# Reworked first layer norm, edge-lookup placement and DMA scheduling in the two-layer graph kernel

A Trainium2 kernel in raw Bass, reviewed for correctness before it was run.

## The reference

~~~python
import numpy as np
import jax
import jax.numpy as jnp
def _softmax(x, axis=-1):
    return jax.nn.softmax(x, axis=axis)
def _gelu(x):
    return jax.nn.gelu(x, approximate=True)
def _silu(x):
    return jax.nn.silu(x)
def _sigmoid(x):
    return jax.nn.sigmoid(x)
def _layernorm(x, axis=-1, eps=1e-05):
    m = jnp.mean(x, axis=axis, keepdims=True)
    v = jnp.var(x, axis=axis, keepdims=True)
    return (x - m) / jnp.sqrt(v + eps)
def _scatter_add(tgt, idx, src, axis=0):
    return tgt.at[idx].add(src)
def _segment_sum(src, seg, n):
    return jax.ops.segment_sum(src, seg, n)
kernel_name = 'mk_adj_resnorm_d2_adj_r2_546a28'
def setup_inputs(seed: int=0):
    np.random.seed(seed)
    _w = jnp.asarray
    def _rec_inputs():
        import jax
        import jax.numpy as jnp
        _gk = jax.random.key(seed)
        x = -0.0004776 + 1.001 * jax.random.normal(jax.random.fold_in(_gk, 1), (1354, 512), jnp.float32)
        _a = jax.random.bernoulli(jax.random.fold_in(_gk, 2), 0.00295421, (1354, 1354))
        _a = jnp.logical_or(_a, jnp.eye(1354, dtype=bool))
        _af = _a.astype(jnp.float32)
        adj = _af
        return (x, adj)
    x, adj = _rec_inputs()
    def _L0_gnn_setup():
        import jax, jax.numpy as jnp
        import numpy as np
        N, H, E, HEADS = (1500, 512, 10000, 8)
        DK = H // HEADS
        key = jax.random.key(seed)
        k1, k2, k3, k4 = jax.random.split(key, 4)
        inst_feature = jax.random.normal(k1, (N, H), dtype=jnp.float32)
        rel_pair_index = jax.random.randint(k2, (E, 2), 0, N, dtype=jnp.int64)
        agg = jnp.zeros((N, N), dtype=jnp.float32)
        agg = agg.at[rel_pair_index[:, 0], rel_pair_index[:, 1]].set(1.0)
        agg = agg.at[jnp.arange(N), jnp.arange(N)].set(1.0)
        std = float(np.sqrt(2.0 / (H + DK)))
        Wq = jax.random.normal(k3, (H, H), dtype=jnp.float32) * std
        Wk = jax.random.normal(k4, (H, H), dtype=jnp.float32) * std
        bq = jnp.zeros((H,), dtype=jnp.float32)
        bk = jnp.zeros((H,), dtype=jnp.float32)
        return {'inst_feature': inst_feature, 'aggregator_matrix': agg, 'rel_pair_index': rel_pair_index, 'Wq': Wq, 'bq': bq, 'Wk': Wk, 'bk': bk}
    _L0_gnn_all = _L0_gnn_setup()
    _L0_gnn_in = {k: v for k, v in _L0_gnn_all.items() if k in ('rel_pair_index', 'Wq', 'bq', 'Wk', 'bk')}
    del _L0_gnn_all
    def _L1_gnn_setup():
        import jax, jax.numpy as jnp
        import numpy as np
        N = 4096
        IN_FEATURES = 512
        OUT_FEATURES = 512
        key = jax.random.key(seed)
        k_x, k_adj, k_w, k_b = jax.random.split(key, 4)
        x = jax.random.normal(k_x, (N, IN_FEATURES), dtype=jnp.float32)
        adj = jax.random.uniform(k_adj, (N, N), dtype=jnp.float32)
        stdv = 1.0 / np.sqrt(OUT_FEATURES)
        weight = jax.random.uniform(k_w, (IN_FEATURES, OUT_FEATURES), dtype=jnp.float32, minval=-stdv, maxval=stdv)
        bias = jax.random.uniform(k_b, (OUT_FEATURES,), dtype=jnp.float32, minval=-stdv, maxval=stdv)
        return {'x': x, 'adj': adj, 'weight': weight, 'bias': bias}
    _L1_gnn_all = _L1_gnn_setup()
    _L1_gnn_in = {k: v for k, v in _L1_gnn_all.items() if k in ('weight', 'bias')}
    del _L1_gnn_all
    return {'x': x, 'adj': adj, 'L0_gnn_rel_pair_index': _L0_gnn_in['rel_pair_index'], 'L0_gnn_Wq': _L0_gnn_in['Wq'], 'L0_gnn_bq': _L0_gnn_in['bq'], 'L0_gnn_Wk': _L0_gnn_in['Wk'], 'L0_gnn_bk': _L0_gnn_in['bk'], 'L1_gnn_weight': _L1_gnn_in['weight'], 'L1_gnn_bias': _L1_gnn_in['bias']}
def reference(x, adj, L0_gnn_rel_pair_index, L0_gnn_Wq, L0_gnn_bq, L0_gnn_Wk, L0_gnn_bk, L1_gnn_weight, L1_gnn_bias):
    import jax
    import jax.numpy as jnp
    def _L0_gnn_ref(inst_feature, aggregator_matrix, rel_pair_index, Wq, bq, Wk, bk):
        import jax, jax.numpy as jnp
        import numpy as np
        N, H, E, HEADS = (1500, 512, 10000, 8)
        DK = H // HEADS
        n = inst_feature.shape[0]
        sub = rel_pair_index[:, 0]
        obj = rel_pair_index[:, 1]
        q = (inst_feature[sub] @ Wq.T + bq).reshape(-1, HEADS, DK)
        k = (inst_feature[obj] @ Wk.T + bk).reshape(-1, HEADS, DK)
        att = ((q * k).sum(-1) / np.sqrt(DK)).T.astype(inst_feature.dtype)
        scores = jnp.zeros((HEADS, n, n), dtype=inst_feature.dtype)
        scores = scores.at[:, sub, obj].set(att)
        mask = (1.0 - aggregator_matrix).astype(bool)
        scores = jnp.where(mask[None], -jnp.inf, scores)
        di = jnp.arange(n)
        scores = scores.at[:, di, di].set(1e-07)
        attn = jax.nn.softmax(scores, axis=2)
        aggregator_factor = attn.sum(axis=0) / HEADS
        return aggregator_factor @ inst_feature
    def _L1_gnn_ref(x, adj, weight, bias):
        import jax, jax.numpy as jnp
        import numpy as np
        N = 4096
        IN_FEATURES = 512
        OUT_FEATURES = 512
        support = jnp.matmul(x, weight)
        output = jnp.matmul(adj, support)
        return output + bias
    x = _layernorm(x + _L0_gnn_ref(x, adj, L0_gnn_rel_pair_index, L0_gnn_Wq, L0_gnn_bq, L0_gnn_Wk, L0_gnn_bk), axis=-1)
    x = _layernorm(x + _L1_gnn_ref(x, adj, L1_gnn_weight, L1_gnn_bias), axis=-1)
    return x
_drawn_inputs = setup_inputs
def setup_inputs(seed=0):
    import zlib
    import numpy as np
    out = dict(_drawn_inputs(seed))
    spreads = {'L0_gnn_bq': (0.0, 2.0), 'L0_gnn_bk': (0.0, 2.0)}
    factors = {'L0_gnn_Wq': 40.394, 'L0_gnn_Wk': 46.139, 'L1_gnn_bias': 3.95}
    for name, (base, spread) in spreads.items():
        noise = np.random.default_rng([zlib.crc32(name.encode()), seed]).standard_normal(out[name].shape)
        drawn = base * np.exp(spread * noise) if base else spread * noise
        out[name] = jnp.asarray(drawn.astype(out[name].dtype))
    for name, factor in factors.items():
        out[name] = (out[name] * factor).astype(out[name].dtype)
    return out
~~~

## The kernel before

This version passed the check below.

Parts that the change does not touch are left out, as marked.

~~~python
import numpy as np
import concourse.bass as bass
from concourse import mybir
from contextlib import ExitStack
N = 1354
H = 512
E = 10000
HEADS = 8
DK = H // HEADS
P = 128
T = (N + P - 1) // P
LAST = N - (T - 1) * P
NP = T * P
KF = H // P
EP = 125
EC = E // EP
SLOTS = 64
TOP = 8
LOOKED = 40
LEFT = EC - LOOKED
EB = 4
LOOKS = (LEFT + EB - 1) // EB
HOT_PARTS = 3
WORDS_BEFORE = {2: (2,), 3: (3, 4), 4: (5, 6), 5: (7,), 6: (8, 9), 7: (10,)}
FOLDS_AFTER = {0: (2,), 2: (3, 4), 3: (5, 6), 4: (7,), 5: (8, 9), 6: (10,)}
COEFS_AFTER = {1: (2, 3), 2: (3, 5), 3: (5, 7), 4: (7, 8), 5: (8, 10), 6: (10, 11)}
LOW_AFTER = {1: (0,), 2: (1,), 3: (2,), 4: (3, 4), 5: (5,), 6: (6,), 7: (7,), 8: (8,), 9: (9,)}
LOOKS_AFTER = {T - 4: range(0, 2), T - 3: range(2, 5), T - 2: range(5, 7)}
LOOKS_IN_SUMS = 7
LOOKS_IN_MIX = {1: 7, 3: 8, 5: 9}
BIAS_ROW = SLOTS - 1
EARLY = 3
SPANS = [(0, 512), (512, 1024), (1024, N)]
UNITS = KF * len(SPANS)
HALF = H // 2
BIASES = 2 * KF
OUTS = 6
STAGES = 3
RING = 8
YS = 4
GW = H + 2
XS = 64.0
WS = 256.0
TINY = float(np.float32(1e-7))
A0 = float(np.float32(np.exp(-1e-7)))
EPS = 1e-5
FAR = 4096.0
GONE = -1e30
def resnorm_graph(nc, x, adj, pairs, pairs_left, bq, bk, w1, b1, adj_t, wq_t, wk_t, adj_diag, out):
    f32, f16, i32 = mybir.dt.float32, mybir.dt.float16, mybir.dt.int32
    i16, u8 = mybir.dt.int16, mybir.dt.uint8
    ALU, ACT, AX = mybir.AluOpType, mybir.ActivationFunctionType, mybir.AxisListType
    width = [P] * (T - 1) + [LAST]
    with ExitStack() as ctx:
        def sb(name, shape, dt=f32):
            return ctx.enter_context(nc.sbuf_tensor(name, shape, dt))
        def sem(name):
            return ctx.enter_context(nc.semaphore(name))
        row_dram = nc.dram_tensor("row_dram", [LEFT * EP], f16, kind="Internal").ap()
        col_dram = nc.dram_tensor("col_dram", [LEFT * EP], u8, kind="Internal").ap()
        sums_dram = nc.dram_tensor("sums_dram", [NP, GW], f32, kind="Internal").ap()
        adjT_dram = nc.dram_tensor("adjT_dram", [NP, NP], f16, kind="Internal").ap()
        live_map = nc.dram_tensor("live_map", [N, N], f32, kind="Internal").ap()
# ... lines 64 to 145 left out
        EXTRA = SLOTS + 3
# ... lines 147 to 167 left out
        d_s = sb("d_s", [P, 24])
        tr = [ctx.enter_context(nc.psum_tensor(f"tr{i}", [P, 512], f32)) for i in range(3)]
        tr16 = [b[:, :].bitcast(f16) for b in tr]
        acc = [ctx.enter_context(nc.psum_tensor(f"acc{i}", [P, 512], f32)) for i in range(5)]
        WORD, PRE, TOT, MANY, CMP = 0, EC, EC + TOP, EC + 2 * TOP, EC + 2 * TOP + 4
        edges_loaded, left_loaded, w1_loaded, wq_loaded, wk_loaded, bias_loaded = map(sem, ("edges_loaded", "left_loaded", "w1_loaded", "wq_loaded", "wk_loaded", "bias_loaded"))
        x_loaded = [sem(f"x_loaded{i}") for i in range(T)]
        adj_loaded = [sem(f"adj_loaded{i}") for i in range(RING)]
        diag_loaded, counts_stored, idx_ready, edges_looked_up = map(sem, ("diag_loaded", "counts_stored", "idx_ready", "edges_looked_up"))
        row_stored, col_stored, row_spread, col_spread = map(sem, ("row_stored", "col_stored", "row_spread", "col_spread"))
        adjT_stored = [sem(f"adjT_stored{i}") for i in range(2)]
        y_stored = [sem(f"y_stored{i}") for i in range(YS)]
        pad_zeroed, consts, slot_consts, late_consts, bit_eye_ready = map(sem, ("pad_zeroed", "consts", "slot_consts", "late_consts", "bit_eye_ready"))
        dve_step, pool_step, edges_split = map(sem, ("dve_step", "pool_step", "edges_split"))
        x_hi, x_lo, w1_hi, w1_lo = map(sem, ("x_hi", "x_lo", "w1_hi", "w1_lo"))
        adj_cast, words_done, words_folded, table_ready = map(sem, ("adj_cast", "words_done", "words_folded", "table_ready"))
        hot_ready, looked, picked, selected = map(sem, ("hot_ready", "looked", "picked", "selected"))
        sums_done, coefs_ready = map(sem, ("sums_done", "coefs_ready"))
        y_ready, stats_ready, x1_ready, x1_hi, x1_lo = map(sem, ("y_ready", "stats_ready", "x1_ready", "x1_hi", "x1_lo"))
        mix_done, mix_hi, mix_lo, keys_ready, dots_done = map(sem, ("mix_done", "mix_hi", "mix_lo", "keys_ready", "dots_done"))
        moments_ready, root_ready, slot_moments, slot_root = map(sem, ("moments_ready", "root_ready", "slot_moments", "slot_root"))
        top_ready, top_found, flags_ready, numbered, onehot_ready, compacted = map(sem, ("top_ready", "top_found", "flags_ready", "numbered", "onehot_ready", "compacted"))
        count_ready = sem("count_ready")
        slot_idx_ready, xsub_in, xobj_in, gsub_in = map(sem, ("slot_idx_ready", "xsub_in", "xobj_in", "gsub_in"))
        spread_ready, subs_spread, same_ready = map(sem, ("spread_ready", "subs_spread", "same_ready"))
        xsub_T, xobj_T, xsT_ready, xoT_ready, q_done, k_done = map(sem, ("xsub_T", "xobj_T", "xsT_ready", "xoT_ready", "q_done", "k_done"))
        cols_in, scores_ready, scores_spread = map(sem, ("cols_in", "scores_ready", "scores_spread"))
        live_done, exps_in, exps_done, shares_ready, mixed = map(sem, ("live_done", "exps_in", "exps_done", "shares_ready", "mixed"))
        qk_read, change_ready, change_T, dT_hi, dT_lo = map(sem, ("qk_read", "change_ready", "change_T", "dT_hi", "dT_lo"))
        dS_done, right_hi, right_lo, low_ready = map(sem, ("dS_done", "right_hi", "right_lo", "low_ready"))
# ... lines 198 to 213 left out
        KEYS = 1
        KEY_TURNS = 5
        ROWS = KEYS + T * KEY_TURNS
        HEAD_TURNS = 4
        TAIL = 5 + HEADS * HEAD_TURNS
        ROW_TURNS = TAIL + 9
        HALVES = ROWS + T * ROW_TURNS
        MIX = HALVES + 1
        MIX_TURNS = 2
        FINISHED = MIX + KF * MIX_TURNS
        ROW_STEPS = 8 + HEADS * 11 + 3 + 3
# ... lines 225 to 227 left out
        def general_sp(sp):
# ... lines 229 to 239 left out
            sp.wait_ge(turn, FINISHED)
        def general_pool(pool):
            pool.wait_ge(map_idx_ready, 1)
            pool.wait_ge(map_zeroed, 16 * T)
            for c in range(EC):
                nc.gpsimd.indirect_dma_start(
                    out=live_flat, out_offset=bass.IndirectOffsetOnAxis(ap=ed_idx[0:EP, c:c + 1], axis=0),
                    in_=ones[0:EP, 0:1], in_offset=None, bounds_check=N * N - 1, oob_is_err=False).then_inc(map_marked, 16)
                pool.wait_ge(map_marked, 16 * (c + 1))
            pool.wait_ge(turn, FINISHED)
        def general_pe(pe, base):
            mm = nc.tensor.matmul
# ... lines 252 to 304 left out
        def general_act(act):
            A = nc.scalar
# ... lines 307 to 314 left out
            with act.Fori(0, T) as t:
# ... lines 316 to 333 left out
                act.wait_ge(turn, at + TAIL + 7)
                A.activation(d_x1, d_y, ACT.Identity, bias=d_st[:, 9:10], scale=d_st[:, 8:9]).then_inc(turn, 1)
            act.wait_ge(turn, FINISHED)
        def general_dve(dve):
            V = nc.vector
# ... lines 339 to 351 left out
            step(V.tensor_tensor(pos_all, pos_all, ed_lin[0:EP], ALU.add))
            V.tensor_copy(ed_idx[0:EP], pos_all).then_inc(map_idx_ready, 1)
            V.memset(d_adj, 0.0).then_inc(map_clear, 1)
            V.memset(d_live, 0.0).then_inc(turn, 1)
            dve.wait_ge(general_in, 16 * T)
            done = k
            with dve.Fori(0, T) as t:
                at = KEYS + t * KEY_TURNS
                dve.wait_ge(turn, at)
                V.tensor_copy(d_x, x32[:, bass.ds(t, 1), :].rearrange("p o h -> p (o h)")).then_inc(turn, 1)
            s = d_s
            with dve.Fori(0, T) as t:
# ... lines 364 to 412 left out
                dve.wait_ge(turn, at + TAIL + 8)
                V.tensor_copy(x_sb[:, bass.ds(t, 1), :].rearrange("p o h -> p (o h)"), d_x1).then_inc(turn, 1)
                assert k == ROW_STEPS, k
            with dve.Fori(0, T) as t:
# ... lines 417 to 437 left out
        def last_bank(half):
            return (out_bank(T - 1), tr[0])[half]
        def sum_bank(i):
            return (acc[0], acc[1], tr[2])[i % 3]
        def mix_bank(u):
            return acc[(2, 4, 0, 1)[u % 4]]
        def y4(t):
            return (y if t % 4 < 2 else xd)[:, t % 2, :]
        def edge_slice(n):
            return slice(n * EB * EP, min((n + 1) * EB, LEFT) * EP)
        @block.sync
        def _(sp):
# ... lines 450 to 454 left out
            def load_x(t):
                if t == T - 1:
                    sp.wait_ge(pad_zeroed, 1)
                sp.dma_start(x_sb[0:width[t], t, :], rows(x, t)).then_inc(x_loaded[t], 16)
            load_adj(0)
            for t in range(3):
                load_x(t)
            sp.dma_start(left_i, pairs_left).then_inc(left_loaded, 16)
            load_adj(1)
            for t in range(3, T):
                load_x(t)
            for t in range(2, T):
                load_adj(t)
            sp.wait_ge(edges_split, 2)
            sp.dma_start(row_dram.rearrange("(c p) -> c p", c=LEFT), row16[:]).then_inc(row_stored, 16)
            sp.dma_start(col_dram.rearrange("(c p) -> c p", c=LEFT), col8[:]).then_inc(col_stored, 16)
            sp.wait_ge(row_stored, 16)
            sp.dma_start(hot[:, :], row_dram.partition_broadcast(P)).then_inc(row_spread, 16)
            sp.wait_ge(col_stored, 16)
            sp.dma_start(cols[:, :], col_dram.partition_broadcast(P)).then_inc(col_spread, 16)
            sp.dma_start(bias_row[:, :], b1.rearrange("(o h) -> o h", o=1)).then_inc(bias_row_loaded, 16)
            for n, b in enumerate((bq, bk)):
                for k in range(KF):
                    sp.dma_start(bias_col[:, n, k:k + 1], b[k * P:(k + 1) * P].rearrange("(p o) -> p o", o=1)).then_inc(bias_loaded, 16)
            sp.wait_ge(adj_cast, T)
            sp.dma_start(w1_raw, w1.rearrange("(k p) o -> p k o", p=P)).then_inc(w1_loaded, 16)
            for k in range(T):
                if k >= 2:
                    sp.wait_ge(adjT_stored[k % 2], 16 * (k // 2))
                sp.dma_start(adjT_dram[k * P:(k + 1) * P, :], adjT[:, k, :]).then_inc(adjT_stored[k % 2], 16)
            sp.dma_start(wT[:, 0], wq_t.rearrange("(k p) o -> p k o", p=P)).then_inc(wq_loaded, 16)
            sp.dma_start(wT[:, 1], wk_t.rearrange("(k p) o -> p k o", p=P)).then_inc(wk_loaded, 16)
            sp.wait_ge(bias_split, 2)
            sp.dma_start(stackR[BIAS_ROW:BIAS_ROW + 1, :, :], bias_hl[:, :, :]).then_inc(biased, 16)
            with overflow(sp):
                general_sp(sp)
            for t in range(T):
                sp.wait_ge(z_normed, t + 1)
                if t == T - 1:
                    sp.wait_ge(z_half_normed, 1)
                sp.dma_start(rows(out, t), y4(t)[0:width[t]]).then_inc(out_stored[t % 4], 16)
            for b in range(4):
                sp.wait_ge(out_stored[b], 16 * len(range(b, T, 4)))
        @block.gpsimd
        def _(pool):
            nc.gpsimd.memset(x_sb[64:P, T - 1, :], 0.0).then_inc(pad_zeroed, 1)
            pool.wait_ge(pad_zeroed, 1)
            nc.gpsimd.memset(eps[:], EPS).then_inc(consts, 1)
            nc.gpsimd.memset(ones16[:], 1.0).then_inc(pool_step, 1)
            nc.gpsimd.memset(ones[:], 1.0).then_inc(pool_step, 1)
            nc.gpsimd.memset(ident[:], 0.0).then_inc(pool_step, 1)
            pool.wait_ge(pool_step, 3)
            nc.gpsimd.affine_select(out=ident16[:], in_=ones16[:], compare_op=ALU.is_equal, fill=0.0,
                                    base=0, pattern=[[-1, P]], channel_multiplier=1).then_inc(consts, 1)
# ... lines 509 to 511 left out
            nc.gpsimd.iota(row_no[:], pattern=[[P, T]], base=0, channel_multiplier=1,
                           allow_small_or_imprecise_dtypes=True).then_inc(consts, 1)
            nc.gpsimd.affine_select(out=ident[:], in_=ident[:], compare_op=ALU.not_equal, fill=1.0,
                                    base=0, pattern=[[-1, P]], channel_multiplier=1).then_inc(slot_consts, 1)
            nc.gpsimd.affine_select(out=below16[:], in_=ones16[:], compare_op=ALU.is_gt, fill=0.0,
                                    base=0, pattern=[[1, P]], channel_multiplier=-1).then_inc(slot_consts, 1)
            nc.gpsimd.iota(slot_of[:].rearrange("p (a b) -> p a b", a=2), pattern=[[0, 2], [1, SLOTS]], base=0, channel_multiplier=0,
                           allow_small_or_imprecise_dtypes=True).then_inc(slot_consts, 1)
            pool.wait_ge(idx_ready, 1)
            for c in range(LOOKED):
                nc.gpsimd.indirect_dma_start(
                    out=ed_adj[0:EP, c:c + 1], out_offset=None, in_=adj_flat,
                    in_offset=bass.IndirectOffsetOnAxis(ap=ed_idx[0:EP, c:c + 1], axis=0)).then_inc(edges_looked_up, 16)
            nc.gpsimd.memset(earlier[:], 1.0).then_inc(late_consts, 1)
            pool.wait_ge(edges_looked_up, 16 * LOOKED)
            for half in range(2):
                pool.wait_ge(late_consts, 1 + half)
                part = earlier[64 * half:64 * half + 64, :]
                nc.gpsimd.affine_select(out=part, in_=part, compare_op=ALU.is_gt, fill=0.0,
                                        base=0, pattern=[[-1, SLOTS]], channel_multiplier=1).then_inc(late_consts, 1)
            pool.wait_ge(late_consts, 3)
            nc.gpsimd.iota(col_no[:], pattern=[[1, NP]], base=0, channel_multiplier=0,
                           allow_small_or_imprecise_dtypes=True).then_inc(late_consts, 1)
            nc.gpsimd.memset(stackL[0:64, :], 1.0).then_inc(ones_laid, 1)
            pool.wait_ge(top_ready, 1)
            for c in range(TOP):
                nc.gpsimd.indirect_dma_start(
                    out=found[0:EP, c:c + 1], out_offset=None, in_=adj_flat,
                    in_offset=bass.IndirectOffsetOnAxis(ap=top_i[0:EP, 3, c:c + 1], axis=0)).then_inc(top_found, 16)
            pool.wait_ge(slot_idx_ready, 1)
            nc.gpsimd.indirect_dma_start(
                out=xobj, out_offset=None, in_=x,
                in_offset=bass.IndirectOffsetOnAxis(ap=slot_i[:, 1:2], axis=0)).then_inc(xobj_in, 16)
            nc.gpsimd.indirect_dma_start(
                out=xsub, out_offset=None, in_=x,
                in_offset=bass.IndirectOffsetOnAxis(ap=slot_i[:, 0:1], axis=0)).then_inc(xsub_in, 16)
            pool.wait_ge(counts_stored, 16)
            for b in range(YS):
                pool.wait_ge(y_stored[b], 16 * len(range(b, T, YS)))
            nc.gpsimd.indirect_dma_start(
                out=gsub, out_offset=None, in_=sums_dram,
                in_offset=bass.IndirectOffsetOnAxis(ap=slot_i[:, 0:1], axis=0)).then_inc(gsub_in, 16)
            pool.wait_ge(ones_laid, 1)
            for b in range(2):
                pool.wait_ge(adjT_stored[b], 16 * len(range(b, T, 2)))
            nc.gpsimd.indirect_dma_start(
                out=stackL[0:BIAS_ROW, :], out_offset=None, in_=adjT_dram,
                in_offset=bass.IndirectOffsetOnAxis(ap=slot_i[0:BIAS_ROW, 0:1], axis=0)).then_inc(cols_in, 16)
            for rows_in in (xsub_in, xobj_in, cols_in, gsub_in):
                pool.wait_ge(rows_in, 16)
            with overflow(pool):
                general_pool(pool)
        @block.scalar
        def _(act):
            def cast_adj(t):
                act.wait_ge(adj_loaded[t % RING], 16 * (t // RING + 1))
                nc.scalar.copy(adjT[:, :, t * P:(t + 1) * P],
                               adj_room(t).rearrange("p (k i) -> p k i", k=T)).then_inc(adj_cast, 1)
            def root(s, floor):
                return nc.scalar.activation(s[:, 10:11], s[:, 7:8], ACT.Sqrt, bias=floor)
            def high_x(t):
                act.wait_ge(x_loaded[t], 16)
                nc.scalar.mul(xs[:, 0, t, :], x_sb[:, t, :], XS).then_inc(x_hi, 1)
            act.dma_start(aii_all, adj_diag).then_inc(diag_loaded, 16)
            act.wait_ge(consts, 1)
            nc.scalar.activation(table_loader[:, 0:1], eps[:], ACT.Sqrt)
            act.wait_ge(consts, 2)
            for k in range(T):
                nc.scalar.mul(bit_eye[:, k, 0:P], ident16[:], float(2 ** k)).then_inc(bit_eye_ready, 1)
            cast_adj(0)
            for t in range(3):
                high_x(t)
            cast_adj(1)
            for t in range(3, T):
                high_x(t)
            cast_adj(2)
            cast_adj(3)
            for i in range(T):
                act.wait_ge(moments_ready, i + 1)
                act.wait_ge(coefs_ready, i + 1)
                root(st[:, i % 2], eps_row[:, i:i + 1]).then_inc(root_ready, 1)
                act.dma_start(sums_dram[i * P:(i + 1) * P, 0:H], y4(i)).then_inc(y_stored[i % YS], 16)
                for t in range(4 + 2 * i, min(6 + 2 * i, T)):
                    cast_adj(t)
                if i == T - 1:
                    act.dma_start(sums_dram.rearrange("(t p) c -> p t c", p=P)[:, :, H:GW], counts[:, :, :]).then_inc(counts_stored, 16)
                act.wait_ge(stats_ready, i + 1)
                nc.scalar.activation(x_sb[:, i, :], y4(i), ACT.Identity, bias=st[:, i % 2, 9:10],
                                     scale=st[:, i % 2, 8:9]).then_inc(x1_ready, 1)
                act.wait_ge(x1_ready, i + 1)
                nc.scalar.mul(x1s[:, 0, i, :], x_sb[:, i, :], XS).then_inc(x1_hi, 1)
            def mix_high(u):
                i, j = SPANS[u // KF]
# ... lines 605 to 620 left out
            last.then_inc(keys_ready, 1)
            act.wait_ge(slot_moments, 1)
            root(st[:, 0], eps[:]).then_inc(slot_root, 1)
            nc.scalar.activation(table_loader[:, 1:2], eps[:], ACT.Exp)
            act.wait_ge(exps_in, 1)
# ... lines 626 to 628 left out
            mix_high(8)
            act.wait_ge(slot_moments, 2)
            root(st[:, 1], eps[:]).then_inc(slot_root, 1)
            mix_high(9)
            act.wait_ge(change_T, 1)
# ... lines 634 to 642 left out
            for t in range(T):
                act.wait_ge(z_moments, t + 1)
                root(st[:, t % 2], eps[:]).then_inc(z_root, 1)
                act.wait_ge(z_stats, t + 1)
                part = y4(t) if t < T - 1 else y4(t)[:, 0:HALF]
                nc.scalar.activation(part, part, ACT.Identity, bias=st[:, t % 2, 9:10],
                                     scale=st[:, t % 2, 8:9]).then_inc(z_normed, 1)
        @block.vector
        def _(dve):
# ... lines 652 to 657 left out
            V = nc.vector
# ... lines 659 to 668 left out
            step(V.tensor_tensor(lin, lin, ein, ALU.mult))
            V.tensor_copy(ed_idx[0:EP], lin).then_inc(idx_ready, 1)
            step(V.tensor_tensor(eok, e[:, :, 0], e[:, :, 1], ALU.not_equal))
            step(V.tensor_tensor(eok, eok, ein, ALU.mult))
            step(V.scalar_tensor_tensor(ed_key[0:EP], e[:, :, 0], 2048.0, e[:, :, 1], ALU.mult, ALU.add))
            step(V.scalar_tensor_tensor(ed_key[0:EP], ed_key[0:EP], 1.0, eok, ALU.add, ALU.mult))
            def split_left():
# ... lines 676 to 680 left out
                step(V.tensor_scalar(left_n, left_n, P - 1, None, ALU.bitwise_and))
                V.tensor_copy(row16[:], left_n[:, :, 0]).then_inc(edges_split, 1)
                V.tensor_copy(col8[:], left_n[:, :, 1]).then_inc(edges_split, 1)
            def edge_bits():
                whole, block_no = ed_n[0:EP, LOOKED:EC], ed_block[0:EP, LOOKED:EC]
# ... lines 686 to 704 left out
            def coefs(first, last):
# ... lines 706 to 709 left out
                step(V.tensor_scalar(inv[:, col], inv[:, col], 1.0, None, ALU.add))
                V.scalar_tensor_tensor(eps_row[:, col], inv[:, col], EPS, inv[:, col], ALU.mult, ALU.mult).then_inc(coefs_ready, last - first)
            def moments(s, v):
                step(V.bn_stats(s[:, 0:6], v))
                return V.bn_aggr(s[:, 6:8], s[:, 0:6])
            def scale_shift(s):
                step(V.reciprocal(s[:, 8:9], s[:, 10:11]))
                return V.tensor_scalar(s[:, 9:10], s[:, 6:7], -1.0, s[:, 8:9], ALU.mult, ALU.mult)
            def hot_part(n):
                a, b = LEFT * EP * n // HOT_PARTS, LEFT * EP * (n + 1) // HOT_PARTS
                dve.wait_ge(row_spread, 16)
                V.tensor_scalar(hot[:, a:b], hot[:, a:b], row_no[:, 0:1], None, ALU.is_equal).then_inc(hot_ready, 1)
            def pick(n):
                dve.wait_ge(looked, n + 1)
                dve.wait_ge(col_spread, 16)
                part, bank = edge_slice(n), tr[n % 2]
                V.scalar_tensor_tensor(hot[:, part], cols[:, part], row_no[:, 0:1], bank[:, 0:part.stop - part.start],
                                       ALU.is_equal, ALU.mult).then_inc(picked, 1)
            def mix_low(u):
                i, j = SPANS[u // KF]
# ... lines 730 to 748 left out
            edge_bits()
            for t in range(9, T):
                split_x(t)
            def add_sums(i):
                dve.wait_ge(sums_done, i + 1)
                dve.wait_ge(coefs_ready, i + 1)
                if i >= YS:
                    dve.wait_ge(x1_ready, i - YS + 1)
                    dve.wait_ge(y_stored[i % YS], 16 * (i // YS))
                V.scalar_tensor_tensor(y4(i), sum_bank(i)[:, :], gain[:, i:i + 1], x_sb[:, i, :],
                                       ALU.mult, ALU.add).then_inc(y_ready, 1)
                dve.wait_ge(y_ready, i + 1)
                if i >= 2:
                    dve.wait_ge(x1_ready, i - 1)
                moments(st[:, i % 2], y4(i)).then_inc(moments_ready, 1)
            def scale_shift_of(i):
                dve.wait_ge(root_ready, i + 1)
                scale_shift(st[:, i % 2]).then_inc(stats_ready, 1)
            def low_x1(i):
                dve.wait_ge(x1_hi, i + 1)
                V.scalar_tensor_tensor(x1s[:, 1, i, :], x_sb[:, i, :], XS, x1s[:, 0, i, :],
                                       ALU.mult, ALU.subtract).then_inc(x1_lo, 1)
            for i in range(T):
                add_sums(i)
                for t in FOLDS_AFTER.get(i, ()):
                    fold(t)
                if i in COEFS_AFTER:
                    coefs(*COEFS_AFTER[i])
                if i < 4:
                    for t in LOW_AFTER.get(i, ()):
                        low_x1(t)
                if i == T - 1:
                    pick(LOOKS_IN_SUMS)
                scale_shift_of(i)
                if 3 <= i < 3 + HOT_PARTS:
                    hot_part(i - 3)
                if T - 1 in FOLDS_AFTER.get(i, ()):
                    dve.wait_ge(dve_step, steps)
                    V.tensor_copy(table[:], folded[:]).then_inc(table_ready, 1)
                for n in LOOKS_AFTER.get(i, ()):
                    pick(n)
                if i >= 4:
                    for t in LOW_AFTER.get(i, ()):
                        low_x1(t)
            for n in range(LOOKS_IN_SUMS + 1, LOOKS):
                pick(n)
            low_x1(T - 1)
            V.memset(mix[:, :, :, N:NP], 0.0)
            dve.wait_ge(slot_consts, 3)
            step(V.tensor_copy(slot_no[:, :, :], slot_of[:, :].unsqueeze(2).broadcast_to([P, P, TOP])))
            word, bit, cand, ekey = ed_word[0:EP], ed_bit[0:EP, LOOKED:EC], ed_cand[0:EP], ed_key[0:EP]
            best, ti, got = top_key[0:EP], top_i[0:EP], found[0:EP]
            dve.wait_ge(selected, 1)
            step(V.tensor_copy(word, acc[3][0:EP, WORD:WORD + LEFT]))
            step(V.tensor_tensor(word, word, bit, ALU.bitwise_and))
            step(V.scalar_tensor_tensor(cand[:, LOOKED:EC], word, 0.0, ekey[:, LOOKED:EC], ALU.is_gt, ALU.mult))
            dve.wait_ge(edges_looked_up, 16 * LOOKED)
            step(V.scalar_tensor_tensor(cand[:, 0:LOOKED], ed_adj[0:EP], 1.0, ekey[:, 0:LOOKED], ALU.is_equal, ALU.mult))
            step(V.max(best, cand))
            step(V.tensor_copy(ti[:, 0], best))
            step(V.tensor_scalar(ti[:, 1], ti[:, 0], 11, None, ALU.logical_shift_right))
            step(V.tensor_scalar(ti[:, 2], ti[:, 0], 2047, None, ALU.bitwise_and))
            V.tensor_copy(top3[0:EP, :, 0], ti[:, 1]).then_inc(dve_step, 1)
            V.tensor_scalar(top3[0:EP, :, 1], ti[:, 2], -1.0, None, ALU.add).then_inc(dve_step, 1)
            V.memset(top3[0:EP, :, 2], 1.0).then_inc(dve_step, 1)
            steps += 3
# ... lines 815 to 841 left out
            step(V.scalar_tensor_tensor(total[:], acc[3][:, MANY:MANY + 1], 2.0 * SLOTS, seen[:, TOP - 1:TOP], ALU.mult, ALU.add))
            V.tensor_scalar(count_i[:], total[:], float(E), None, ALU.min).then_inc(count_ready, 1)
            step(V.tensor_scalar(fits, total[:], float(SLOTS), None, ALU.is_le))
            sub, key, valid = slot[:, 3:4], slot[:, 4:5], slot[:, 2:3]
# ... lines 846 to 886 left out
            norm_a, norm_b = st[:, 0], st[:, 1]
            moments(norm_a, kk).then_inc(slot_moments, 1)
            mix_low(6)
            dve.wait_ge(bias_loaded, 16 * BIASES)
# ... lines 891 to 898 left out
            last.then_inc(qk_read, 1)
            dve.wait_ge(slot_root, 1)
            step(scale_shift(norm_a))
            step(V.tensor_scalar(norm_a[:, 8:10], norm_a[:, 8:10], rep, None, ALU.mult))
# ... lines 903 to 949 left out
            step(V.tensor_tensor(q, q, tr[2][:, :], ALU.add))
            moments(norm_b, q).then_inc(slot_moments, 1)
            dve.wait_ge(slot_root, 2)
            step(scale_shift(norm_b))
            step(V.tensor_scalar(norm_b[:, 8:10], norm_b[:, 8:10], rep, None, ALU.mult))
# ... lines 955 to 969 left out
            def finish_stats(t):
                dve.wait_ge(z_root, t + 1)
                scale_shift(st[:, t % 2]).then_inc(z_stats, 1)
            for t in range(T - 1):
                dve.wait_ge(out_done, t + 1)
                if t >= 4:
                    dve.wait_ge(out_stored[t % 4], 16 * (t // 4))
                V.scalar_tensor_tensor(y4(t), out_bank(t)[:, :], 1.0 / WS, x_sb[:, t, :], ALU.mult, ALU.add).then_inc(z_ready, 1)
                dve.wait_ge(z_ready, t + 1)
                if t >= 2:
                    dve.wait_ge(z_normed, t - 1)
                moments(st[:, t % 2], y4(t)).then_inc(z_moments, 1)
                if t >= 1:
                    finish_stats(t - 1)
# ... lines 984 to 997 left out
            step(ins)
            V.bn_aggr(st[:, t % 2, 6:8], last_st[:, 0:12]).then_inc(z_moments, 1)
            finish_stats(t)
            dve.wait_ge(z_stats, T)
            V.tensor_scalar(part, part, st[:, t % 2, 8:9], st[:, t % 2, 9:10], ALU.mult, ALU.add).then_inc(z_half_normed, 1)
        @block.tensor
        def _(pe):
# ... lines 1005 to 1008 left out
            def words(t):
# ... lines 1010 to 1014 left out
                last.then_inc(words_done, 1)
            def sum_neighbours(i, ks):
                for k in ks:
                    if i == 0:
# ... lines 1019 to 1024 left out
            def look(n):
                part = edge_slice(n)
                if n == 0:
                    pe.wait_ge(words_folded, T)
                    pe.wait_ge(table_ready, 1)
                pe.wait_ge(hot_ready, -(-part.stop * HOT_PARTS // (LEFT * EP)))
                if n >= 2:
                    pe.wait_ge(picked, n - 1)
                mm(tr[n % 2][:, 0:part.stop - part.start], table[:], hot[:, part], start=True, stop=True).then_inc(looked, 1)
            pe.wait_ge(consts, 4 + T)
            keep_warm(40)
            pe.wait_ge(bit_eye_ready, T)
            words(0)
            sum_neighbours(0, range(0, 3))
            words(1)
            sum_neighbours(1, range(0, 3))
            sum_neighbours(0, range(3, 6))
            sum_neighbours(1, range(3, 6))
            sum_neighbours(0, range(6, 9))
            sum_neighbours(1, range(6, 9))
            sum_neighbours(0, range(9, T))
            sum_neighbours(1, range(9, T))
            for i in range(2, T):
                for t in WORDS_BEFORE.get(i, ()):
                    words(t)
                if i >= 3:
                    pe.wait_ge(y_ready, i - 2)
                sum_neighbours(i, range(T))
                for n in LOOKS_AFTER.get(i, ()):
                    look(n)
            def mix_rows(first, last):
                for n in range(first, last):
                    u, k = divmod(n, T)
                    i, j = SPANS[u // KF]
                    f = u % KF
                    if k == 0 and 2 <= u < 4:
                        pe.wait_ge(y_ready, T - 3 + u)
                    elif k == 0 and u >= 4:
                        pe.wait_ge(mix_lo, u - 3)
                    if u == 0:
                        pe.wait_ge(x1_lo, k + 1)
                    for half in range(2):
                        ins = mm(mix_bank(u)[:, 0:j - i], x1s[0:width[k], half, k, f * P:(f + 1) * P], adjT[0:width[k], k, i:j],
                                 start=(k == 0 and half == 0), stop=(k == T - 1 and half == 1))
                    if k == T - 1:
                        ins.then_inc(mix_done, 1)
            def select(n):
                pe.wait_ge(picked, n + 1)
                for c in range(n * EB, min((n + 1) * EB, LEFT)):
                    last = mm(acc[3][0:EP, WORD + c:WORD + c + 1], hot[:, c * EP:(c + 1) * EP], ones16[:, 0:1], start=True, stop=True)
                if n == LOOKS - 1:
                    last.then_inc(selected, 1)
            for n in range(9):
                mix_rows(n, n + 1)
                if n in LOOKS_IN_MIX:
                    look(LOOKS_IN_MIX[n])
            for n in range(LOOKS_IN_SUMS):
                select(n)
            mix_rows(11, 12)
            for n in range(LOOKS_IN_SUMS, LOOKS):
                select(n)
            mix_rows(12, 13)
            mix_rows(13, 20)
            mix_rows(9, 11)
            mix_rows(20, 54)
            pe.wait_ge(flags_ready, 1)
            mm(acc[3][:, PRE:PRE + TOP], below16[0:EP, :], flag[0:EP, :], start=True, stop=True)
            mm(acc[3][:, MANY:MANY + 1], ones16[0:EP, :], many16[0:EP, :], start=True, stop=True)
            mm(acc[3][:, TOT:TOT + TOP], ones16[0:EP, :], flag[0:EP, :], start=True, stop=True).then_inc(numbered, 1)
            mix_rows(54, 61)
            pe.wait_ge(onehot_ready, 1)
# ... lines 1096 to 1099 left out
            pe.wait_ge(spread_ready, 1)
            mm(tr[0][:, 0:192], ones[0:64, :], spread[0:64, 0:192], start=True, stop=True).then_inc(subs_spread, 1)
            mix_rows(66, 73)
            pe.wait_ge(xobj_in, 16)
# ... lines 1104 to 1130 left out
            pe.wait_ge(scores_ready, 1)
            mm(tr[1][:, :], ones[0:64, :], spread[0:64, :], start=True, stop=True).then_inc(scores_spread, 1)
            mm(tr[2][:, HEADS:HEADS + 1], same[0:64, :], small[0:64, 3:4], start=True, stop=True).then_inc(live_done, 1)
            mix_rows(85, 98)
            pe.wait_ge(shares_ready, 1)
            mm(tr[2][:, :], vsame[0:64, :], xobj[0:64, :], start=True, stop=True).then_inc(mixed, 1)
            mix_rows(98, 112)
            pe.wait_ge(change_ready, 1)
# ... lines 1139 to 1184 left out
_INS = ['x', 'adj', 'L0_gnn_rel_pair_index', 'pairs_left', 'L0_gnn_bq', 'L0_gnn_bk', 'L1_gnn_weight', 'L1_gnn_bias', 'adj_T', 'L0_gnn_Wq_T', 'L0_gnn_Wk_T', 'adj_diag']
# ... lines 1186 to 1197 left out
def kernel(**inputs):
# ... lines 1199 to 1205 left out
    for name in _INS:
        a = _np.ascontiguousarray(inputs[name])
        arrays[f"in_{name}"] = a
        args.append(nc.dram_tensor(f"in_{name}", a.shape, _mybir.dt.from_np(a.dtype), kind="ExternalInput").ap())
    args.append(nc.dram_tensor("out_0", (N, H), _mybir.dt.float32, kind="ExternalOutput").ap())
# ... lines 1211 to 1214 left out
~~~

## The change

The first layer norm stops using `bn_stats` on VectorE. The row sum now comes from the accumulator of the residual instruction, and the sum of squares from a ScalarE `Square` with an accumulator, so VectorE does less per row block. The table lookups and selections of the remaining edges move into the middle of the neighbour sums so that TensorE does not wait for them. The row and column round trip through DRAM moves to the ScalarE queue, and the adjacency store is held until most of the indirect edge lookups have landed.

~~~diff
--- before.py
+++ after.py
@@ -20,15 +20,17 @@
 LEFT = EC - LOOKED
 EB = 4
 LOOKS = (LEFT + EB - 1) // EB
 HOT_PARTS = 3
-WORDS_BEFORE = {2: (2,), 3: (3, 4), 4: (5, 6), 5: (7,), 6: (8, 9), 7: (10,)}
-FOLDS_AFTER = {0: (2,), 2: (3, 4), 3: (5, 6), 4: (7,), 5: (8, 9), 6: (10,)}
-COEFS_AFTER = {1: (2, 3), 2: (3, 5), 3: (5, 7), 4: (7, 8), 5: (8, 10), 6: (10, 11)}
-LOW_AFTER = {1: (0,), 2: (1,), 3: (2,), 4: (3, 4), 5: (5,), 6: (6,), 7: (7,), 8: (8,), 9: (9,)}
-LOOKS_AFTER = {T - 4: range(0, 2), T - 3: range(2, 5), T - 2: range(5, 7)}
-LOOKS_IN_SUMS = 7
-LOOKS_IN_MIX = {1: 7, 3: 8, 5: 9}
+WORDS_BEFORE = {2: (2,), 3: (3, 4), 4: (5, 6), 5: (7, 8), 6: (9, 10)}
+FOLDS_AFTER = {0: (2,), 2: (3, 4), 3: (5, 6), 4: (7, 8), 5: (9, 10)}
+COEFS_AFTER = {1: (2, 3), 2: (3, 5), 3: (5, 7), 4: (7, 9), 5: (9, 11)}
+MIDDLE = 6
+LOOKS_WITHIN = {T - 4: (0, 1), T - 3: (2, 3), T - 2: (4, 5), T - 1: (6, 7)}
+LOOKS_IN_MIX = {2: 8, 4: 9}
+SELECTS_IN_SUMS = 6
+SELECTS_IN_MIX = {6: (6, 7)}
+LOOKED_FIRST = LOOKED - 4
 BIAS_ROW = SLOTS - 1
 EARLY = 3
 SPANS = [(0, 512), (512, 1024), (1024, N)]
 UNITS = KF * len(SPANS)
@@ -173,8 +175,9 @@
         edges_loaded, left_loaded, w1_loaded, wq_loaded, wk_loaded, bias_loaded = map(sem, ("edges_loaded", "left_loaded", "w1_loaded", "wq_loaded", "wk_loaded", "bias_loaded"))
         x_loaded = [sem(f"x_loaded{i}") for i in range(T)]
         adj_loaded = [sem(f"adj_loaded{i}") for i in range(RING)]
         diag_loaded, counts_stored, idx_ready, edges_looked_up = map(sem, ("diag_loaded", "counts_stored", "idx_ready", "edges_looked_up"))
+        last_looked_up = sem("last_looked_up")
         row_stored, col_stored, row_spread, col_spread = map(sem, ("row_stored", "col_stored", "row_spread", "col_spread"))
         adjT_stored = [sem(f"adjT_stored{i}") for i in range(2)]
         y_stored = [sem(f"y_stored{i}") for i in range(YS)]
         pad_zeroed, consts, slot_consts, late_consts, bit_eye_ready = map(sem, ("pad_zeroed", "consts", "slot_consts", "late_consts", "bit_eye_ready"))
@@ -184,9 +187,9 @@
         hot_ready, looked, picked, selected = map(sem, ("hot_ready", "looked", "picked", "selected"))
         sums_done, coefs_ready = map(sem, ("sums_done", "coefs_ready"))
         y_ready, stats_ready, x1_ready, x1_hi, x1_lo = map(sem, ("y_ready", "stats_ready", "x1_ready", "x1_hi", "x1_lo"))
         mix_done, mix_hi, mix_lo, keys_ready, dots_done = map(sem, ("mix_done", "mix_hi", "mix_lo", "keys_ready", "dots_done"))
-        moments_ready, root_ready, slot_moments, slot_root = map(sem, ("moments_ready", "root_ready", "slot_moments", "slot_root"))
+        mean_ready, squares_ready, root_ready, slot_moments, slot_root = map(sem, ("mean_ready", "squares_ready", "root_ready", "slot_moments", "slot_root"))
         top_ready, top_found, flags_ready, numbered, onehot_ready, compacted = map(sem, ("top_ready", "top_found", "flags_ready", "numbered", "onehot_ready", "compacted"))
         count_ready = sem("count_ready")
         slot_idx_ready, xsub_in, xobj_in, gsub_in = map(sem, ("slot_idx_ready", "xsub_in", "xobj_in", "gsub_in"))
         spread_ready, subs_spread, same_ready = map(sem, ("spread_ready", "subs_spread", "same_ready"))
@@ -464,21 +467,15 @@
             for t in range(3, T):
                 load_x(t)
             for t in range(2, T):
                 load_adj(t)
-            sp.wait_ge(edges_split, 2)
-            sp.dma_start(row_dram.rearrange("(c p) -> c p", c=LEFT), row16[:]).then_inc(row_stored, 16)
-            sp.dma_start(col_dram.rearrange("(c p) -> c p", c=LEFT), col8[:]).then_inc(col_stored, 16)
-            sp.wait_ge(row_stored, 16)
-            sp.dma_start(hot[:, :], row_dram.partition_broadcast(P)).then_inc(row_spread, 16)
-            sp.wait_ge(col_stored, 16)
-            sp.dma_start(cols[:, :], col_dram.partition_broadcast(P)).then_inc(col_spread, 16)
             sp.dma_start(bias_row[:, :], b1.rearrange("(o h) -> o h", o=1)).then_inc(bias_row_loaded, 16)
             for n, b in enumerate((bq, bk)):
                 for k in range(KF):
                     sp.dma_start(bias_col[:, n, k:k + 1], b[k * P:(k + 1) * P].rearrange("(p o) -> p o", o=1)).then_inc(bias_loaded, 16)
             sp.wait_ge(adj_cast, T)
             sp.dma_start(w1_raw, w1.rearrange("(k p) o -> p k o", p=P)).then_inc(w1_loaded, 16)
+            sp.wait_ge(edges_looked_up, 16 * LOOKED_FIRST)
             for k in range(T):
                 if k >= 2:
                     sp.wait_ge(adjT_stored[k % 2], 16 * (k // 2))
                 sp.dma_start(adjT_dram[k * P:(k + 1) * P, :], adjT[:, k, :]).then_inc(adjT_stored[k % 2], 16)
@@ -520,11 +517,12 @@
             pool.wait_ge(idx_ready, 1)
             for c in range(LOOKED):
                 nc.gpsimd.indirect_dma_start(
                     out=ed_adj[0:EP, c:c + 1], out_offset=None, in_=adj_flat,
-                    in_offset=bass.IndirectOffsetOnAxis(ap=ed_idx[0:EP, c:c + 1], axis=0)).then_inc(edges_looked_up, 16)
+                    in_offset=bass.IndirectOffsetOnAxis(ap=ed_idx[0:EP, c:c + 1], axis=0)).then_inc(edges_looked_up if c < LOOKED_FIRST else last_looked_up, 16)
             nc.gpsimd.memset(earlier[:], 1.0).then_inc(late_consts, 1)
-            pool.wait_ge(edges_looked_up, 16 * LOOKED)
+            pool.wait_ge(edges_looked_up, 16 * LOOKED_FIRST)
+            pool.wait_ge(last_looked_up, 16 * (LOOKED - LOOKED_FIRST))
             for half in range(2):
                 pool.wait_ge(late_consts, 1 + half)
                 part = earlier[64 * half:64 * half + 64, :]
                 nc.gpsimd.affine_select(out=part, in_=part, compare_op=ALU.is_gt, fill=0.0,
@@ -583,15 +581,26 @@
                 high_x(t)
             cast_adj(1)
             for t in range(3, T):
                 high_x(t)
+            act.wait_ge(edges_split, 2)
+            act.dma_start(row_dram.rearrange("(c p) -> c p", c=LEFT), row16[:]).then_inc(row_stored, 16)
+            act.dma_start(col_dram.rearrange("(c p) -> c p", c=LEFT), col8[:]).then_inc(col_stored, 16)
             cast_adj(2)
             cast_adj(3)
             for i in range(T):
-                act.wait_ge(moments_ready, i + 1)
+                s = st[:, i % 2]
+                act.wait_ge(mean_ready, i + 1)
+                nc.scalar.activation(x1s[:, 0, i, :], y4(i), ACT.Square, bias=s[:, 6:7], accum_out=s[:, 7:8]).then_inc(squares_ready, 1)
                 act.wait_ge(coefs_ready, i + 1)
-                root(st[:, i % 2], eps_row[:, i:i + 1]).then_inc(root_ready, 1)
+                act.wait_ge(squares_ready, i + 1)
+                nc.scalar.activation(s[:, 10:11], s[:, 7:8], ACT.Sqrt, bias=eps_row[:, i:i + 1], scale=1.0 / H).then_inc(root_ready, 1)
                 act.dma_start(sums_dram[i * P:(i + 1) * P, 0:H], y4(i)).then_inc(y_stored[i % YS], 16)
+                if i == 1:
+                    act.wait_ge(row_stored, 16)
+                    act.dma_start(hot[:, :], row_dram.partition_broadcast(P)).then_inc(row_spread, 16)
+                    act.wait_ge(col_stored, 16)
+                    act.dma_start(cols[:, :], col_dram.partition_broadcast(P)).then_inc(col_spread, 16)
                 for t in range(4 + 2 * i, min(6 + 2 * i, T)):
                     cast_adj(t)
                 if i == T - 1:
                     act.dma_start(sums_dram.rearrange("(t p) c -> p t c", p=P)[:, :, H:GW], counts[:, :, :]).then_inc(counts_stored, 16)
@@ -754,17 +763,20 @@
                 dve.wait_ge(coefs_ready, i + 1)
                 if i >= YS:
                     dve.wait_ge(x1_ready, i - YS + 1)
                     dve.wait_ge(y_stored[i % YS], 16 * (i // YS))
-                V.scalar_tensor_tensor(y4(i), sum_bank(i)[:, :], gain[:, i:i + 1], x_sb[:, i, :],
-                                       ALU.mult, ALU.add).then_inc(y_ready, 1)
-                dve.wait_ge(y_ready, i + 1)
                 if i >= 2:
                     dve.wait_ge(x1_ready, i - 1)
-                moments(st[:, i % 2], y4(i)).then_inc(moments_ready, 1)
+                s = st[:, i % 2]
+                V.scalar_tensor_tensor(y4(i), sum_bank(i)[:, :], gain[:, i:i + 1], x_sb[:, i, :],
+                                       ALU.mult, ALU.add, accum_out=s[:, 0:1]).then_inc(y_ready, 1)
+                dve.wait_ge(y_ready, i + 1)
+                V.tensor_scalar(s[:, 6:7], s[:, 0:1], -1.0 / H, None, ALU.mult).then_inc(mean_ready, 1)
             def scale_shift_of(i):
+                s = st[:, i % 2]
                 dve.wait_ge(root_ready, i + 1)
-                scale_shift(st[:, i % 2]).then_inc(stats_ready, 1)
+                step(V.reciprocal(s[:, 8:9], s[:, 10:11]))
+                V.tensor_tensor(s[:, 9:10], s[:, 6:7], s[:, 8:9], ALU.mult).then_inc(stats_ready, 1)
             def low_x1(i):
                 dve.wait_ge(x1_hi, i + 1)
                 V.scalar_tensor_tensor(x1s[:, 1, i, :], x_sb[:, i, :], XS, x1s[:, 0, i, :],
                                        ALU.mult, ALU.subtract).then_inc(x1_lo, 1)
@@ -773,26 +785,22 @@
                 for t in FOLDS_AFTER.get(i, ()):
                     fold(t)
                 if i in COEFS_AFTER:
                     coefs(*COEFS_AFTER[i])
-                if i < 4:
-                    for t in LOW_AFTER.get(i, ()):
-                        low_x1(t)
                 if i == T - 1:
-                    pick(LOOKS_IN_SUMS)
+                    for n in LOOKS_IN_MIX.values():
+                        pick(n)
+                if i >= 1 and i < T - 1:
+                    low_x1(i - 1)
                 scale_shift_of(i)
                 if 3 <= i < 3 + HOT_PARTS:
                     hot_part(i - 3)
                 if T - 1 in FOLDS_AFTER.get(i, ()):
                     dve.wait_ge(dve_step, steps)
                     V.tensor_copy(table[:], folded[:]).then_inc(table_ready, 1)
-                for n in LOOKS_AFTER.get(i, ()):
+                for n in LOOKS_WITHIN.get(i + 1, ()):
                     pick(n)
-                if i >= 4:
-                    for t in LOW_AFTER.get(i, ()):
-                        low_x1(t)
-            for n in range(LOOKS_IN_SUMS + 1, LOOKS):
-                pick(n)
+            low_x1(T - 2)
             low_x1(T - 1)
             V.memset(mix[:, :, :, N:NP], 0.0)
             dve.wait_ge(slot_consts, 3)
             step(V.tensor_copy(slot_no[:, :, :], slot_of[:, :].unsqueeze(2).broadcast_to([P, P, TOP])))
@@ -801,9 +809,10 @@
             dve.wait_ge(selected, 1)
             step(V.tensor_copy(word, acc[3][0:EP, WORD:WORD + LEFT]))
             step(V.tensor_tensor(word, word, bit, ALU.bitwise_and))
             step(V.scalar_tensor_tensor(cand[:, LOOKED:EC], word, 0.0, ekey[:, LOOKED:EC], ALU.is_gt, ALU.mult))
-            dve.wait_ge(edges_looked_up, 16 * LOOKED)
+            dve.wait_ge(edges_looked_up, 16 * LOOKED_FIRST)
+            dve.wait_ge(last_looked_up, 16 * (LOOKED - LOOKED_FIRST))
             step(V.scalar_tensor_tensor(cand[:, 0:LOOKED], ed_adj[0:EP], 1.0, ekey[:, 0:LOOKED], ALU.is_equal, ALU.mult))
             step(V.max(best, cand))
             step(V.tensor_copy(ti[:, 0], best))
             step(V.tensor_scalar(ti[:, 1], ti[:, 0], 11, None, ALU.logical_shift_right))
@@ -1030,8 +1039,14 @@
                 pe.wait_ge(hot_ready, -(-part.stop * HOT_PARTS // (LEFT * EP)))
                 if n >= 2:
                     pe.wait_ge(picked, n - 1)
                 mm(tr[n % 2][:, 0:part.stop - part.start], table[:], hot[:, part], start=True, stop=True).then_inc(looked, 1)
+            def select(n):
+                pe.wait_ge(picked, n + 1)
+                for c in range(n * EB, min((n + 1) * EB, LEFT)):
+                    last = mm(acc[3][0:EP, WORD + c:WORD + c + 1], hot[:, c * EP:(c + 1) * EP], ones16[:, 0:1], start=True, stop=True)
+                if n == LOOKS - 1:
+                    last.then_inc(selected, 1)
             pe.wait_ge(consts, 4 + T)
             keep_warm(40)
             pe.wait_ge(bit_eye_ready, T)
             words(0)
@@ -1048,11 +1063,15 @@
                 for t in WORDS_BEFORE.get(i, ()):
                     words(t)
                 if i >= 3:
                     pe.wait_ge(y_ready, i - 2)
-                sum_neighbours(i, range(T))
-                for n in LOOKS_AFTER.get(i, ()):
+                sum_neighbours(i, range(MIDDLE))
+                for n in LOOKS_WITHIN.get(i, ()):
                     look(n)
+                if i == T - 1:
+                    for n in range(SELECTS_IN_SUMS):
+                        select(n)
+                sum_neighbours(i, range(MIDDLE, T))
             def mix_rows(first, last):
                 for n in range(first, last):
                     u, k = divmod(n, T)
                     i, j = SPANS[u // KF]
@@ -1067,24 +1086,17 @@
                         ins = mm(mix_bank(u)[:, 0:j - i], x1s[0:width[k], half, k, f * P:(f + 1) * P], adjT[0:width[k], k, i:j],
                                  start=(k == 0 and half == 0), stop=(k == T - 1 and half == 1))
                     if k == T - 1:
                         ins.then_inc(mix_done, 1)
-            def select(n):
-                pe.wait_ge(picked, n + 1)
-                for c in range(n * EB, min((n + 1) * EB, LEFT)):
-                    last = mm(acc[3][0:EP, WORD + c:WORD + c + 1], hot[:, c * EP:(c + 1) * EP], ones16[:, 0:1], start=True, stop=True)
-                if n == LOOKS - 1:
-                    last.then_inc(selected, 1)
             for n in range(9):
                 mix_rows(n, n + 1)
                 if n in LOOKS_IN_MIX:
                     look(LOOKS_IN_MIX[n])
-            for n in range(LOOKS_IN_SUMS):
-                select(n)
-            mix_rows(11, 12)
-            for n in range(LOOKS_IN_SUMS, LOOKS):
-                select(n)
-            mix_rows(12, 13)
+                for m in SELECTS_IN_MIX.get(n, ()):
+                    select(m)
+            select(8)
+            select(9)
+            mix_rows(11, 13)
             mix_rows(13, 20)
             mix_rows(9, 11)
             mix_rows(20, 54)
             pe.wait_ge(flags_ready, 1)
~~~

## The check

The check is the build for the chip, then a run in the instruction-level simulator with its race detector on. The run must end, and the outputs must be finite and agree with the reference within bounds. The ways it can end:

A. it passes
B. a data race: two accesses to the same memory (SBUF, PSUM or DRAM) that nothing orders, a PSUM bank conflict among them
C. a semaphore race: a wait that different increments can meet, or an increment or clear that is not ordered with a wait and can change what the wait sees
D. deadlock or hang: instructions wait on each other for ever, whether the build finds the cycle, the simulator stops, or the run times out
E. NaN or inf turns up in an output or on the way
F. wrong values: finite, but they differ from the reference by more than the check allows
G. a read of memory that was never written or still holds another tile's data, or an access out of bounds
H. the build refuses the kernel: no space, an operand or instruction that the hardware rules do not allow, or a check of the builder such as low-precision accumulation
I. the chip stops the program with an error

## The review, before the run

The constants are T=11, LOOKS=10, MIDDLE=6 and LOOKED_FIRST=36. Unseen allocations and helpers limit certainty; the visible code can be traced in full.

**Layer-norm statistics in `st[:, i % 2]`.**
- Column 0 is written by the residual instruction and read after `dve.wait_ge(y_ready, i + 1)`.
- Column 6 holds minus the mean. It reaches ScalarE through `mean_ready`. VectorE's later read of it is ordered through `root_ready`.
- Column 7 is written by `Square` and read by `Sqrt` after `act.wait_ge(squares_ready, i + 1)`.
- For reuse two trips later, `dve.wait_ge(x1_ready, i - 1)` now stands before the first write of the slot. ScalarE's writes of columns 7 and 10 follow its earlier `stats_ready` wait. Closed.

**Numerics.** `Square` with bias −mean gives the centred squares, and `scale=1.0 / H` with `eps_row` gives the population variance. The shift is −mean × rstd. The discarded squares go to `x1s` as f16 and are a few tens at most, so they do not overflow. The accumulator column is fp32. The residual's accumulator is a sum.

**`x1s[:, 0, i, :]` as scratch.** `Square` writes it first. The final high half overwrites it on the same engine, after `squares_ready` and `x1_ready` have been waited for. `low_x1` and TensorE read it only after `x1_hi` and `x1_lo`.

**`y4` reuse.** The new `Square` read precedes the `x1_ready` increment for which trip i+4 waits. The `y_stored` waits are unchanged.

**Folds and coefficients.**
- `coefs_ready` is assumed to stand at 2 before the loop, then rises to 3, 5, 7, 9 and 11 after trips 1 to 5. Trip i needs i+1, and trips 3, 4, 5 and 6 find 5, 7, 9 and 11.
- Words 7 and 8 before sum 5 need cast 8, which ScalarE makes in trip 2. Words 9 and 10 need cast 10, made in trip 3.

**Looks and picks.**
- TensorE does looks 0–1, 2–3, 4–5 and 6–7 inside sums 7 to 10. VectorE picks them at the end of trips 6 to 9.
- Look n waits for `picked` n−1, so look 6 needs pick 4 from trip 8. No cycle follows.
- Selects 0–5 inside sum 10 need `picked` 6, also from trip 8.
- Picks 8 and 9 now precede `scale_shift_of(10)`. They need looks 8 and 9, after mix rows 2 and 4, and so `x1_lo` ≥ 5. VectorE has already supplied 9, since `low_x1(0)` to `low_x1(8)` run in trips 1 to 9.
- Mix rows 0–8 need `x1_lo` of at most 9. Rows 9 and 10 come after the last selects. Closed.

**PSUM banks.** Sum 10 accumulates in `acc[1]`, the looks use `tr[0]` and `tr[1]`, and the selects use `acc[3]`. Interleaving therefore never clears a partial sum. Look 0 waits for all `words_folded`, which retires the word banks before the early selects.

**DMA order.**
- `row_dram` and `col_dram` are written after `edges_split` reaches 2 and read back after their store semaphores. The hot parts and picks wait for `row_spread` and `col_spread`.
- ScalarE waits for `edges_split` after all `high_x` calls and casts 0 and 1. This is safe unless the unseen `split_left` call depends on cast 2, and the first folds need only casts 0 and 1.

**Lookup semaphores.** 36 × 16 go to `edges_looked_up` and 4 × 16 to `last_looked_up`. Every wait asks for a full total, so DMAs that finish out of order cannot satisfy it early. VectorE, which reads `ed_adj`, and Pool both wait for both semaphores. SP's new wait depends only on early Pool work and on what that waits for: VectorE's `idx_ready` and, behind it, SP's edge load.

**Least trusted place.** The earlier write into `x1s`, now before casts 4+2i, would be wrong if `adj_room` shared that storage. The same holds for the bias loads, which no longer wait for the row and column round trip. Nothing visible shows such sharing: `low_x1` takes no `adj_cast` wait of its own, which suggests `x1s` stands apart.

Chances: A 80%, B 7%, C 2%, D 4%, E 1%, F 2%, G 1%, H 3%, I 0%.

Forecast: A

## The result

The version passed the check. It also gave the right result on a Trainium2 chip.

## Why

The run passed, and the visible code gives an ordering for the places taken up below, except those under "Not settled". No run with a part left out is shown, so every slip below is reasoned from the code and not run.

**Looks, picks and selects.** `LOOKS_WITHIN` puts looks 0–1, 2–3, 4–5 and 6–7 inside sums 7, 8, 9 and 10. VectorE picks them through `LOOKS_WITHIN.get(i + 1, ())`, at the end of trips 6 to 9. Look n waits with `pe.wait_ge(picked, n - 1)`, so look 7 needs six picks, and trip 8 supplies the sixth. The selects inside sum 10 stop at select 5 and also need six.

With `.get(i, ())`, picks 6 and 7 would fall at the end of trip 10, after pick 8. VectorE would stand in `pick(8)` at `dve.wait_ge(looked, n + 1)`, with pick 6 later in its code. TensorE would stand in `look(8)`, after mix row 2, waiting for `picked` 7 with only 6 given. That is a deadlock.

**Mix rows.** In trip 10 VectorE runs `pick(8)` and `pick(9)` before the trailing `low_x1(T - 2)`. TensorE reaches looks 8 and 9 after mix rows 2 and 4, which need `x1_lo` 3 and 5. Trips 1 to 9 have already supplied 9. Had look 9 been placed after mix row 9, TensorE would wait for `x1_lo` 10 ahead of the look, while VectorE waited in `pick(9)` ahead of the instruction that gives it.

**Open accumulation groups.** Sums 7 to 10 use `acc[1]`, `tr[2]`, `acc[0]` and `acc[1]`. Looks use `tr[n % 2]` and selects use `acc[3]`. The Trainium skill's PSUM page says a starting matmul clears the written-bits of its whole bank on the quadrants it writes. Rotating the looks over three `tr` banks would put look 2 into the open sum 8 in `tr[2]`, and that sum would lose its first six terms.

**Statistics.** Column 6 now holds minus the mean. `Square` adds it as bias, so the squares are centred. `scale=1.0 / H` turns their sum into the population variance. The shift is `s[:, 6:7]` times `s[:, 8:9]`. Keeping the old `scale_shift` helper would multiply by −1.0 once more and give a wrong sign; keeping `root` would omit the division by H.

The accumulator reads are ordered by `dve.wait_ge(y_ready, i + 1)` and `act.wait_ge(squares_ready, i + 1)`. After the loop, `low_x1(T - 1)` waits for `x1_hi`, so the later `moments(norm_a, kk)` cannot overwrite the slot while ScalarE still uses it.

**Scratch in `x1s`.** `Square` writes `x1s[:, 0, i, :]`, and the final high half is written by the same engine after `squares_ready` and `x1_ready`. Readers wait for `x1_hi` or `x1_lo`, which come later.

**Split lookup semaphore.** SP waits for 16 × 36 on `edges_looked_up`, exactly what the first 36 lookups give. The last four go to `last_looked_up`. VectorE, which reads `ed_adj`, and Pool, which is not seen to read it, each wait for both totals. A single semaphore with 40 lookups in flight would let increments of the last four make up that count. The Trainium skill's DMA page describes this for transfers that share a semaphore.

**Moved round trip.** ScalarE waits for `edges_split` 2 before the stores, and for `row_stored` and `col_stored` before the broadcasts. `hot_part` and `pick` wait for `row_spread` and `col_spread`.

**Not settled.** The storage of `x1s` and `adj_room`, the bodies of `fold`, `words` and `load_adj`, and the place where `split_left` is called are left out. The pass shows they fit, but not by what margin.

## On a chip

The chip run gave the right result, which answers for that run what the simulator left open. A simulator pass alone does not show how closely the chip's activation tables match the simulated `Square` and `Sqrt`; the Trainium skill's ScalarE page says square roots come from fitted tables with a loose error budget. Nothing shown says how often the chip run was repeated, so rare timings stay open.

## The review in hindsight

The forecast was right. The deciding step was the count of looks against picks: "look 6 needs pick 4 from trip 8", together with "VectorE has already supplied 9" for `x1_lo`. With picks 6 and 7 made at the end of trip 9, which is what looks 8 and 9 wait for, these counts close the visible waits running both ways between VectorE and TensorE in the last trip. The bank list for sum 10 closed the PSUM question for that sum, though sums 7 to 9 also hold looks, and their banks deserved the same line.

This claim had no support in the printed code: the squares are "a few tens at most". Neither the dtype of `x1s` nor the range of `y4` is shown, so this was an estimate. The review also left out the slot's reuse after the loop, where `norm_a` takes the slot of trip 10; the wait in `low_x1(T - 1)` covers it.

The place named as least trusted rests on left-out allocations, so the review could do no more there than name it.

## What to carry to other kernels

When work moves between two engines' loops, write out both orders with numbers for the last trip, and check that no producer sits behind a wait that its own consumer must release. When matmuls are inserted into the middle of an accumulation, list the bank of every open group against the bank of every insertion. When a wait is to pass after only some of several DMAs in flight, give that group its own semaphore and wait for its full total. When a stored statistic changes sign or scale, follow it through every later formula.
